# A change to a kernel

A Trainium2 kernel in raw Bass. Each change is traced through the code before it is run; then its result is given, and at the end why.

## The inputs

From the reference program:

~~~python
kernel_name = 'mk_conv_preact_d2_conv_nchw64_r2_6f18e0'
~~~

The reference program's inputs, by name, type and shape:

~~~text
x: float32 [8, 32, 80, 80]
L0_conv_w_off: float32 [18, 32, 3, 3]
L0_conv_b_off: float32 [18]
L0_conv_w_dcn: float32 [32, 32, 3, 3]
L0_conv_b_dcn: float32 [32]
L0_conv_gamma: float32 [32]
L0_conv_beta: float32 [32]
L0_conv_run_mean: float32 [32]
L0_conv_run_var: float32 [32]
L1_conv_w_om1: float32 [27, 32, 3, 3]
L1_conv_b_om1: float32 [27]
L1_conv_w_dcn1: float32 [32, 32, 3, 3]
L1_conv_bn1_g: float32 [32]
L1_conv_bn1_b: float32 [32]
L1_conv_bn1_m: float32 [32]
L1_conv_bn1_v: float32 [32]
L1_conv_w_om2: float32 [27, 32, 3, 3]
L1_conv_b_om2: float32 [27]
L1_conv_w_dcn2: float32 [32, 32, 3, 3]
L1_conv_bn2_g: float32 [32]
L1_conv_bn2_b: float32 [32]
L1_conv_bn2_m: float32 [32]
L1_conv_bn2_v: float32 [32]
~~~

## The kernel

This version passes the check below. Parts that the changes do not touch are left out, as marked.

~~~python
import numpy as np
import concourse.bass as bass
from concourse import mybir
from contextlib import ExitStack
from collections import namedtuple
B, C, H, W = 8, 32, 80, 80
HALVES, IMG = 2, 4
PAIRS = 4
P = IMG * C
R2 = 2 * C
TAPS, GROUPS, TPG = 9, 3, 3
PW = W + 2
LEAD = PW + 2
ITS, BT = 9, 6
LASTP = 108
ENTRIES = BT * (128 * (ITS - 1) + LASTP)
PADLEN = LEAD + ENTRIES + PW + 2
CORNERS = 4
ROW = CORNERS * C
TS = 16
TR, TC = 16, 8
TX = W // TC
NT = W // TS
TILES = NT * NT
UNITS = 4
IDXS = UNITS * TAPS
XL = 26 * 256
DENSE = 26
SH = 5
RUN = SH * R2
EDGE = 200
WENT = ENTRIES + EDGE
NTB = 3
GBUF = 3
TAPB = 3
PREP = 13
TENTS, TENTS_AT = 4, 8
REACH = 1.0
EPS = 1e-5
CHUNKS = 4
STRIPS, SROWS, SCOLS, SFIRST = 12, 4, 64, 16
WY = 10
# ... lines 43 to 49 stand in the diff
TAPW1 = WY1 * C
L0, C1, C2 = 0, 1, 2
NO = {L0: 18, C1: 27, C2: 27}
(P_BDCN, P_GAMMA, P_BETA, P_MEAN, P_VAR, P_G1, P_B1, P_M1, P_V1, P_G2, P_B2, P_M2, P_V2) = range(13)
NPAR = 13
Seg = namedtuple("Seg", "z kind s p first src dst table tiles")
Slot = namedtuple("Slot", "seg t0 dt q")
Step = namedtuple("Step", "seg t q u v po i n prep before closes ahead wg drain built")
Round = namedtuple("Round", "g s k u v built pairs")
ALL = tuple(range(TILES))
REST = tuple(t for t in ALL if t // NT in (0, 4) or t % NT == 4)
GATHERED = [tuple(t for t in ALL if p not in C1_ROWS or t % NT == 4
                  or not C1_ROWS[p][0] <= t // NT * TS < C1_ROWS[p][1]) for p in range(PAIRS)]
HALF_STRIPS = [(C1_ROWS[p][1] - C1_ROWS[p][0]) // 2 if p in C1_ROWS else 0 for p in range(PAIRS)]
def build_program(nc, x, w_off, b_off, w_dcn, par, ident_d, base_y_d, base_x_d, bbase_d, out):
    f32, i32, u32 = mybir.dt.float32, mybir.dt.int32, mybir.dt.uint32
    ALU, ACT = mybir.AluOpType, mybir.ActivationFunctionType
    xo = [nc.dram_tensor(f"xo{i}", (2, 2, TAPS, 128), f32, kind="Internal") for i in range(2)]
    xo1 = [nc.dram_tensor(f"xo1_{i}", (2, 2, TAPS, 128), f32, kind="Internal") for i in range(2)]
    x1 = nc.dram_tensor("x1", (P, H * PW), f32, kind="Internal").ap()
    wtabs = [nc.dram_tensor(f"wtab{h}", (2 * WENT, R2), f32, kind="Internal") for h in range(HALVES)]
    tables = [nc.dram_tensor(f"table{g}", (2 * ENTRIES, R2), f32, kind="Internal").ap() for g in range(2 * PAIRS)]
    ctx = ExitStack()
    with ctx:
        def sb(name, shape, dt=f32):
            return ctx.enter_context(nc.sbuf_tensor(name, shape, dt))
        def ps(name, shape):
            return ctx.enter_context(nc.psum_tensor(name, shape, f32))
        def sem(name):
            return ctx.enter_context(nc.semaphore(name))
        X = sb("X", [P, HALVES, XL])
        PADS = [sb(f"PAD{i}", [P, PADLEN]) for i in range(3)]
        PAD = [p[:, LEAD:] for p in PADS]
        XIN = PADS[1][:, 0:H * W]
        G = sb("G", [128, UNITS, TAPS, ROW])
        SUM = sb("SUM", [128, 2, TAPS, C])
        IDX = sb("IDX", [128, GBUF, IDXS], u32)
        W4 = sb("W4", [128, 2, IDXS, CORNERS])
        FMAX = sb("FMAX", [128, IDXS * 2])
        FLAG = sb("FLAG", [1, 1], i32)
        CHK = sb("CHK", [128, 2])
        MASK = sb("MASK", [128, UNITS, TAPS])
        Q = sb("Q", [128, IDXS, 2])
        QI = sb("QI", [128, IDXS, 2], i32)
        QF = sb("QF", [128, IDXS, 2])
        SIDE3 = sb("SIDES", [128, 8 * IDXS])
        SIDES = SIDE3[:, 0:6 * IDXS].rearrange("p (n two s) -> p n two s", two=2, s=3)
        GT = SIDE3[:, 6 * IDXS:8 * IDXS].rearrange("p (n two) -> p n two", two=2)
        SIDES_C2 = SIDE3[:, 0:4 * IDXS].rearrange("p (n two s) -> p n two s", two=2, s=2)
        GT_C2 = SIDE3[:, 0:2 * IDXS].rearrange("p (n two) -> p n two", two=2)
        WEIGHTS = [W4[:, 0], W4[:, 1], SIDE3[:, 4 * IDXS:8 * IDXS].rearrange("p (n s) -> p n s", s=CORNERS)]
        FLAT = sb("FLAT", [128, IDXS])
        OFFS = sb("OFFS", [128, 2, 128])
        SAMP = sb("SAMP", [TPG * C, 2, GROUPS, 128])
        T1 = sb("T1", [P, 2, 256])
        TB = [sb(f"TB{i}", [128, 2, BT * R2]) for i in range(NTB)]
        IDENT = sb("IDENT", [128, 128])
        BASE_Y = sb("BASE_Y", [128, NT * TAPS])
        BASE_X = sb("BASE_X", [128, 2 * NT * TAPS])
        BBASE = sb("BBASE", [128, IDXS])
        ARENA = sb("ARENA", [128, 8060])
        def arena(at, n):
            return ARENA[:, at:at + n]
        def offset_weights(at, s):
            return arena(at, TAPS * IMG * NO[s]).rearrange("p (k o) -> p k o", k=TAPS)
        WOFF = [offset_weights(0, L0), offset_weights(648, C1), offset_weights(7088, C2)]
        W9 = arena(1620, 648).rearrange("p (q n s) -> p q n s", q=2, n=IDXS)
        WIN = [arena(2268 + 1600 * i, 1600).rearrange("p (d f) -> p d f", d=SH) for i in range(2)]
        PROD = [arena(5468 + 864 * i, 864).rearrange("p (s c) -> p s c", s=9) for i in range(GROUPS)]
        TXF = [ARENA[0:W, 2304 * i:2304 * (i + 1)] for i in range(2)]
        TXB = [t.rearrange("p (b k n) -> p b k n", b=2, k=TAPS) for t in TXF]
        def spare(at, n, rows_=128):
            return PADS[1][0:rows_, 5120 + at:5120 + at + n]
        def lent(at, n, rows_=128):
            return X[0:rows_, 0, at:at + n]
        def lent_at(p):
            first, end = C1_ROWS[p]
            return 2 * C * (end - first + WY1 + 1)
        XT1 = {p: lent(0, lent_at(p), W).rearrange("p (b y c) -> p b y c", b=2, c=C) for p in C1_ROWS}
        TX1F = {p: [lent(lent_at(p) + 1152 * i, 1152, W) for i in range(2)] for p in C1_ROWS}
# ... lines 130 to 224 left out
        tx1_abs = sem("tx1_abs")
        tx1_ready = sem("tx1_ready")
        taps1 = sem("taps1")
# ... lines 228 to 257 left out
        GSEG = ([Seg(main, "g", C1, p, sum(len(t) for t in GATHERED[:p]), p // 2, (2, 0)[p // 2], p, GATHERED[p]) for p in range(PAIRS)]
# ... lines 259 to 268 left out
        def following(seg):
            if seg.kind == "c":
                return None
            line = DSEG if seg.kind == "d" else SSEG if seg.kind == "s" else GSEG if seg.z is main else FSEG[seg.p // 2]
            at = line.index(seg) + 1
            if at == len(line) or (seg.z is not main):
                return None
            return line[at]
        def columns(i):
            return LASTP if i == ITS - 1 else 128
        def rows(p):
            return slice(R2 * (p % 2), R2 * (p % 2) + R2)
        def rect(t):
            return (t // NT) * (TS * PW) + (t % NT) * TS
        def padded(buf, off):
            return PAD[buf][:, bass.ds(off, TS * PW)].rearrange("p (r c) -> p r c", c=PW)[:, :, 0:TS]
        def pad_tile(seg, t):
            rect2 = PADS[seg.dst][rows(seg.p), bass.ds(rect(tile(seg, t)) + LEAD + PW + 1, TS * PW)]
            return rect2.rearrange("p (r c) -> p r c", c=PW)[:, :, 0:TS].rearrange("p r (s c) -> p s r c", c=TC)
        def x_tile(seg, t):
            rect2 = X[rows(seg.p), seg.p // 2, bass.ds(rect(tile(seg, t)), TS * PW)]
            return rect2.rearrange("p (r c) -> p r c", c=PW)[:, :, 0:TS].rearrange("p r (s c) -> p s r c", c=TC)
        def strip_row(seg, t):
            return (C1_ROWS[seg.p][0] if seg.kind == "c" else SFIRST) + SROWS * t
        def half_out(seg, t):
            at = LEAD + (strip_row(seg, t // 2) + t % 2 * 2 + 1) * PW + 1
            return PADS[seg.dst][rows(seg.p), at:at + 2 * PW].rearrange("p (r c) -> p r c", c=PW)[:, :, 0:SCOLS]
        def column_groups(p):
            first, end = C1_ROWS[p]
            r0, r1 = first - 1 - BELOW1, end + 1 + WY1 - 1 - BELOW1
            return r0, [(r, min(8, r1 - r)) for r in range(r0, r1, 8)]
        def column_evacs(p, half):
            return sum((len(column_groups(j)[1]) + 1 - half) // 2 for j in C1_ROWS if j <= p)
        def x_strip(seg, t):
            at = strip_row(seg, t) * PW
            return X[rows(seg.p), seg.p // 2, at:at + SROWS * PW].rearrange("p (r c) -> p r c", c=PW)[:, :, 0:SCOLS]
        def strip4(ap):
            return ap.rearrange("p (r c) -> p r c", c=SCOLS)
        def x_flat(seg, t):
            return X[rows(seg.p), seg.p // 2, bass.ds(t * 256, 256)]
        def flat4(ap):
            return ap.rearrange("p (s r c) -> p s r c", s=2, c=TC)
        def x_rows(ps_, h, r0, r1):
            return X[ps_, h, 0:H * PW].rearrange("p (r c) -> p r c", c=PW)[:, r0:r1, 0:W]
        def interior(ps_, buf, r0, r1):
            return PADS[buf][ps_, LEAD + PW:LEAD + PW + H * PW].rearrange("p (r c) -> p r c", c=PW)[:, r0:r1, 1:1 + W]
        def past(n, least):
            return not (isinstance(n, int) and n < least)
        def out_slot(seg, po):
            return OUT[0][:, po * 256:(po + 1) * 256] if seg.z is main and seg.s == C2 else OUT[po][:, 0:256]
        def out_tile(seg, po):
            return out_slot(seg, po)[rows(seg.p), :]
        SETUP = 15
        NORM = 21
        def norm_mark(k):
            return SETUP + NORM * k + 18
        def tile(seg, t):
            return seg.tiles[t] if isinstance(t, int) else t
        def loop(eng, on, count, slots, n0, u0, v0):
            z = slots[0].seg.z
            assert len(slots) % 2 == 0
            for slot_ in slots:
                assert slot_.t0 + 2 + slot_.dt * (count - 1) < len(slot_.seg.tiles)
            with eng.Fori(0, count) as j:
                before = None
                for i, slot_ in enumerate(slots):
                    seg, t, k = slot_.seg, slot_.t0 + slot_.dt * j, len(slots) * j + i
                    n = n0 + k
                    u, v, po = u0 + k, v0 + UNITS * k, (u0 + i) % 2
                    prep = (seg, t + 2, slot_.q, n, seg.first + t + 2)
                    on.consume(Step(seg, t, slot_.q, u, v, po, seg.first + t, n, prep, before, i + 1 == len(slots), None, 0, False, 0))
                    before = (seg, t, u, po)
            k = count * len(slots)
            return n0 + k, u0 + k, v0 + UNITS * k
        def mix(on, c, kinds, gseg, at, dseg, at_d, cseg, at_c):
            before = None
            for i, kind in enumerate(kinds):
                seg = {"g": gseg, "d": dseg, "c": cseg}[kind]
                t = {"g": at, "d": at_d, "c": at_c}[kind] + kinds[:i].count(kind)
                prep = ahead = None
                if kind == "c":
                    if t % 2 and t + 1 < len(seg.tiles):
                        prep = (seg, t // 2 + 1, 0, c.n, seg.first // 2 + t // 2 + 1)
                else:
                    seg2, t2 = seg, t + 2
                    if t2 >= len(seg.tiles):
# ... lines 355 to 361 stand in the diff
                before = (seg, t, c.u, c.u % 2)
                c.n += prep is not None
                c.u += 1
                c.v += 2 if kind == "c" else UNITS
                if kind != "g":
                    c.wg += 6 if kind == "c" else 12
                    c.drain = kind == "c"
                if kind == "c":
                    c.half += 1
        def buffer_of(seg, t):
            if seg.tiles is REST:
                return slot(seg, t)
            return (seg.first + t) % 2
        def slots_of(kinds, gseg, at, dseg, at_d):
            res = []
            for i, kind in enumerate(kinds):
                k, dt = kinds[:i].count(kind), kinds.count(kind)
                seg, t = (dseg, at_d + k) if kind == "d" else (gseg, at + k)
                res.append(Slot(seg, t, dt, (seg.first + t) % 2))
            return res
        def builds(on, its, kb, seg, windows):
            for i in its:
                on.build_step(kb, i, seg, windows)
        KB = {("w", 0): 0, ("t", 0): 1, ("w", 1): 2}
        KB.update({("t", g): g + 2 for g in range(1, 2 * PAIRS)})
        KB_GENERAL = 2 * PAIRS + 2
        ENDS = {}
        class Count:
            def __init__(self):
                self.n = self.u = self.v = self.wg = self.half = self.built = 0
                self.drain = False
                self.pairs = 0
        def builds_of(on, c, its, kb, seg, windows):
            for i in its:
                on.build_step(kb, i, seg, windows, halves=c.half, upto=c.pairs)
            c.built += len(its)
        def schedule(eng, on):
            c = Count()
            on.norm(0, 0, None, XIN)
            builds_of(on, c, range(ITS), KB["w", 0], DSEG[0], True)
            for q in range(2):
                on.prepare(DSEG[0], q, q, q, q)
            c.n = 2
            mix(on, c, "d" * DENSE, None, 0, DSEG[0], 0, None, 0)
            on.norm(1, 0, 0, None, c.u)
            for q in range(2):
                on.prepare(GSEG[0], q, q, c.n + q, q)
            c.n += 2
            builds_of(on, c, range(ITS), KB["t", 0], GSEG[0], False)
            g, d = GSEG[0], DSEG[1]
            on.norm(2, 1, None, None)
            for k in range(2):
                builds_of(on, c, WBUILD[k], KB["w", 1], DSEG[2], True)
                mix(on, c, MIXED, g, 11 * k, d, 13 * k, None, 0)
            on.norm(3, 0, 1, None, c.u)
            on.spill()
            for k in range(2):
                mix(on, c, "g", g, 22 + k, None, 0, None, 0)
                builds_of(on, c, WBUILD[k], KB["t", 1], GSEG[1], False)
            mix(on, c, "g", g, 24, None, 0, None, 0)
            ENDS[0] = c.u
            for p in C1_ROWS:
                g, s = GSEG[p], CSEG[p]
                on.columns1(p, c.built, c.half)
                c.pairs = p
                on.prepare(s, 0, 0, c.n, s.first // 2)
                c.n += 1
                if p < PAIRS - 1:
                    mix(on, c, MIXED_C, g, 0, DSEG[p + 1], 0, s, 0)
# ... lines 431 to 439 stand in the diff
                        mix(on, c, "gcgc", g, 2 * k, None, 0, s, 2 * k)
                        builds_of(on, c, range(3 * k, 3 * k + 3), KB["t", PAIRS], GSEG[PAIRS], False)
                    mix(on, c, "gc" * 10 + "g", g, 6, None, 0, s, 6)
                ENDS[p] = c.u
            on.unlend(c.half)
            assert (c.n, c.u, c.v, c.wg, c.half) == (PREPS_C2, U_C2, V_C2, WG_C2, HALF)
            strips_and_tiles(on, c.n, c.u)
        def strips_and_tiles(on, n, u):
            on.calibrate(n)
            on.prepare(SSEG[0], 0, 0, n, 0)
            n += 1
            built = ITS * (KB["t", PAIRS] + 1)
            on.columns(0, built, 0)
            on.first_strip()
            for p in range(PAIRS):
                g, s = GSEG[PAIRS + p], SSEG[p]
                before = None
                for k in range(STRIPS):
                    if k == 2 and p:
                        on.pair_done(p - 1)
                    now = Round(g, s, k, u, V_C2 + UNITS * (u - U_C2), built, p + 1)
                    sprep = next_strip(s, k, n)
                    n += sprep is not None
                    gprep = next_gathered(g, k, n)
                    n += gprep is not None
                    on.round_(now, before, sprep, gprep, k == STRIPS - 1)
                    before, u = now, u + 2
                    if p + 1 < PAIRS and k < ITS:
                        if k == 0:
                            on.finished(ENDS[p + 1])
                        on.build_step(KB["t", PAIRS + p + 1], k, GSEG[PAIRS + p + 1], False, s.first + k + 1, p + 1)
                        built += 1
                if p + 1 < PAIRS:
                    on.columns(p + 1, built, s.first + STRIPS)
                else:
                    on.check(s.first + STRIPS)
                gprep = next_gathered(g, STRIPS, n)
                on.consume(Step(g, STRIPS, slot(g, STRIPS), u, V_C2 + UNITS * (u - U_C2), u % 2, g.first + STRIPS, n, gprep, None, True, None, 0, False, 0))
                n, u = n + (gprep is not None), u + 1
            on.pair_done(PAIRS - 1)
        def slot(g, t):
            return (g.first + t - C1_TILES) % GBUF
        def next_gathered(seg, t, n):
            t += 2
            if t >= len(seg.tiles):
                t, seg = t - len(seg.tiles), following(seg)
            return seg and (seg, t, slot(seg, t), n, seg.first + t)
        def next_strip(seg, t, n):
            t += 1
            if t >= STRIPS:
                t, seg = 0, following(seg)
            return seg and (seg, t, t % 2, n, seg.first + t)
        def paired(seg, t):
            return seg.z is main and isinstance(t, int)
        def turned(seg, t):
            m_out = 2 * NO[seg.s]
            each = 64 if paired(seg, t) else m_out
            return OFFT[:, 0:2 * each].rearrange("p (tt r) -> p tt r", tt=2)[:, :, 0:m_out].rearrange("p tt (im o) -> p tt im o", im=2)
        def unit(now, b, kind):
            return now.v + 2 * b + kind
        def strip_unit(b):
            return b // 2 * 2 + 1 - b % 2
        def general_path(eng, on):
            k = 6
            on.restore()
            for h in range(HALVES):
                n = u = 0
                for i, seg in enumerate(FSEG[h]):
                    if i == 0:
                        on.norm(k, h, None, None)
                        k += 1
                    if seg.s == C1:
                        on.norm(k, h, seg.p % 2, None, u, seg.z)
                        k += 1
                    if seg.s == C2:
                        on.finished(u, seg.z)
                    builds(on, range(ITS), KB_GENERAL + 6 * h + i, seg, False)
                    for q in range(2):
                        on.prepare(seg, q, (seg.first + q) % 2, n + q, seg.first + q)
                    n += 2
# ... lines 520 to 546 left out
        def _(sp):
# ... lines 548 to 585 left out
            def windows_ready(h):
                for k in range(NTB):
                    sp.wait_ge(stored[k], 16 * ITS // NTB * (KB["w", h] + 1))
# ... lines 589 to 715 left out
        def _(pool):
# ... lines 717 to 728 left out
            def gather_segment(seg, kb):
                for k in range(NTB):
                    pool.wait_ge(stored[k], 16 * ITS // NTB * (kb + 1))
                count, bufs = len(seg.tiles), GBUF if seg.tiles is REST else 2
                first = buffer_of(seg, 0)
                with pool.Fori(0, count // bufs) as j:
                    for i in range(bufs):
                        gather_tile(seg, seg.first + i + bufs * j, (first + i) % bufs)
                assert count % bufs == 1
                gather_tile(seg, seg.first + count - 1, (first + count - 1) % bufs)
# ... lines 739 to 748 left out
            for g, seg in enumerate(GSEG):
                gather_segment(seg, KB["t", g])
# ... lines 751 to 756 left out
        def _(pe):
            class on:
# ... lines 759 to 797 left out
                def columns1(p, built, halves):
# ... lines 799 to 805 left out
                    for j, (row, count) in enumerate(groups):
                        pe.wait_ge(xt1_evac[j % 2], start[j % 2] + j // 2)
                        for r in range(count):
# ... lines 809 to 974 left out
                def calibrate(n):
                    pe.wait_ge(main.out_read, U_C2 + 2)
                    pe.wait_ge(weighted1, 18 * HALF)
                    for e in tb_evac:
                        pe.wait_ge(e, ITS * (KB["t", PAIRS] + 1))
# ... lines 980 to 1048 left out
                def round_(now, before, sprep, gprep, closes):
                    masks = min(now.g.first + now.k + 2, GSEG[-1].first + len(REST))
# ... lines 1051 to 1096 left out
        def _(act):
            class on:
# ... lines 1099 to 1123 left out
                def columns1(p, built, halves):
# ... lines 1125 to 1128 left out
                    for j, (row, count) in list(enumerate(groups))[0::2]:
                        act.wait_ge(xt1_psum, start + j + 1)
                        nc.scalar.activation(XT1[p][:, :, row - r0:row - r0 + count, :],
                                             BTP[0][0:W, 0:count * R2].rearrange("p (y b c) -> p b y c", y=count, b=2), ACT.Copy).then_inc(xt1_evac[0], 1)
                def tents1(seg, t):
                    h = seg.first + t
                    for im in range(2):
                        tx = TX1F[seg.p][im]
                        act.wait_ge(tx1_loaded[im], 16 * (h + 1))
                        nc.scalar.activation(tx, tx, ACT.Abs, bias=NEGP1).then_inc(tx1_abs, 1)
                        act.wait_ge(tx1_abs, 2 * h + im + 1)
                        nc.scalar.activation(tx, tx, ACT.Relu, bias=ONE1, scale=-1.0).then_inc(tx1_ready, 1)
# ... lines 1141 to 1224 left out
                    ps_ = rows(seg.p)
                    act.wait_ge(main.pre_gelu, now.u + kind - U_C2 + 1)
                    nc.scalar.activation(T1[ps_, po], T1[ps_, po], ACT.Gelu).then_inc(main.out_read, 1)
                def residuals(now):
                    g, s, k, u = now.g, now.s, now.k, now.u
                    ps_, h = rows(g.p), g.p // 2
                    act.wait_ge(main.tile_done, u + 1)
                    nc.scalar.activation(flat4(T1[ps_, u % 2]), x_tile(g, k), ACT.Identity,
                                         bias=GN2[ps_, h:h + 1], scale=GNS[ps_, h:h + 1]).then_inc(main.ident_ready, 1)
                    act.wait_ge(main.tile_done, u + 2)
                    nc.scalar.activation(strip4(T1[ps_, (u + 1) % 2]), x_strip(s, k), ACT.Identity,
                                         bias=GN2[ps_, h:h + 1], scale=GNS[ps_, h:h + 1]).then_inc(main.ident_ready, 1)
                def round_(now, before, sprep, gprep, closes):
                    si = now.s.first + now.k
                    if before:
                        on.take_samples(before, UNITS - 1)
                    on.tents(si, 1)
                    if sprep:
                        on.offsets(*sprep)
                    if before:
                        on.gelu(before, 0)
                    on.take_samples(now, 0)
                    if sprep:
                        on.mask(*sprep)
                    if before:
                        on.gelu(before, 1)
                    on.take_samples(now, 1)
                    if sprep:
                        on.tents(si + 1, 0)
                    if gprep:
                        on.offsets(*gprep)
                    on.take_samples(now, 2)
                    on.residuals(now)
                    if gprep:
                        on.mask(*gprep)
                    if closes:
                        on.take_samples(now, UNITS - 1)
                        on.gelu(now, 0)
                        on.gelu(now, 1)
                def pair_done(p):
                    pass
                def restore():
                    pass
                def dense_done(u):
                    pass
                def consume(step):
                    seg, t, u, po, prep = step.seg, step.t, step.u, step.po, step.prep
                    z, s, ps_, h = seg.z, seg.s, rows(seg.p), seg.p // 2
                    if s == C2:
                        act.wait_ge(z.tile_done, u + 1)
                        nc.scalar.activation(flat4(T1[ps_, po]), x_tile(seg, t), ACT.Identity,
                                             bias=GN2[ps_, h:h + 1], scale=GNS[ps_, h:h + 1]).then_inc(z.ident_ready, 1)
                    for b in range(UNITS):
                        act.wait_ge(z.reduced, UNITS * step.i + b + 1 + 2)
                        on.samples(step, b)
                        if prep and b == 2:
                            on.offsets(*prep)
                        if step.ahead and b == 1:
                            on.tents1(*step.ahead)
                    if s == C2:
                        act.wait_ge(z.pre_gelu, c2_count(seg, t, u) + 1)
                        nc.scalar.activation(T1[ps_, po], T1[ps_, po], ACT.Gelu).then_inc(z.out_read, 1)
                    else:
                        on.finish(step)
                    if prep:
                        on.mask(*prep)
                def consume_dense(step):
                    prep = step.prep
                    for b in range(UNITS):
                        act.wait_ge(prod_used, step.wg + 3 * b + 3 + GROUPS)
                        on.samples(step, b)
                        if prep and b == 0:
                            on.offsets(*prep)
                        if prep and b == 1:
                            on.take_offsets(*prep)
                    on.finish(step)
                def consume_half(step):
                    prep = step.prep
                    for im in range(2):
                        act.wait_ge(prod_used, step.wg + 3 * im + 3 + GROUPS)
# ... lines 1305 to 1310 stand in the diff
                def check(strips):
                    pass
            for z in pipes:
                act.sem_inc(z.samp_ready, 2)
                act.sem_inc(z.out_read, 2)
            act.wait_ge(setup_v, 3)
            nc.scalar.activation(TMP[:, :], TMP[:, :], ACT.Sqrt).then_inc(setup_s, 1)
            schedule(act, on)
            if_past_reach(act, lambda: general_path(act, on))
        @block.vector
        def _(dve):
            done = [0]
            def step(ins):
                done[0] += 1
                ins.then_inc(setup_v, 1)
                dve.wait_ge(setup_v, done[0])
            def mask_count(seg, md):
                if seg.z is main:
                    return md
                return md - TILES * (seg.p % 2 + 1)
            class on:
                def norm(k, h, half, src, u=None, z=main):
                    assert done[0] == SETUP + NORM * k
                    ps_ = slice(0, P) if half is None else slice(half * R2, half * R2 + R2)
                    if u is not None:
                        dve.wait_ge(z.tile_done, u + 2)
                    elif k == 2:
                        dve.wait_ge(x_loaded, 16 * HALVES)
                    elif z is not main or k > 5:
                        dve.wait_ge(x_reloaded, 16 * HALVES)
                    for c in range(16):
                        if src is not None:
                            if c % (16 // CHUNKS) == 0:
                                dve.wait_ge(x_first[c // (16 // CHUNKS)], 16)
                            v = src[:, c * 400:(c + 1) * 400]
                        else:
                            v = x_rows(ps_, h, 5 * c, 5 * c + 5)
                        step(nc.vector.bn_stats(out=STATS[ps_, c, :], in_=v))
                    step(nc.vector.bn_aggr(out=MV[ps_, :], in_=STATS[ps_, :, :]))
                    step(nc.vector.tensor_scalar(MV[ps_, 1:2], MV[ps_, 1:2], EPS, None, ALU.add))
                    dve.wait_ge(setup_s, k + 2)
                    step(nc.vector.reciprocal(GNS[ps_, h:h + 1], MV[ps_, 1:2]))
                    step(nc.vector.scalar_tensor_tensor(out=GNB[ps_, h:h + 1], in0=MV[ps_, 0:1], scalar=-1.0,
                                                        in1=GNS[ps_, h:h + 1], op0=ALU.mult, op1=ALU.mult))
                    step(nc.vector.tensor_tensor(out=GN2[ps_, h:h + 1], in0=GNB[ps_, h:h + 1], in1=SHF[ps_, 2:3], op=ALU.add))
                    if k == 2:
                        dve.wait_ge(pads_zeroed, 2)
                    src = x_rows(ps_, h, H // 2, H) if src is None else src[:, H * W // 2:].rearrange("p (r c) -> p r c", c=W)
                    nc.vector.tensor_scalar(interior(ps_, h, H // 2, H), src,
                                            GNS[ps_, h:h + 1], GNB[ps_, h:h + 1], ALU.mult, ALU.add).then_inc(normed_v, 1)
                    dve.wait_ge(normed_v, k + 1)
                    dve.wait_ge(normed_s, k + 1)
                def finished(u, z=main):
                    pass
                def ended(seg, u):
                    dve.wait_ge(seg.z.tile_done, u + 2)
                def build_step(kb, i, seg, windows, strips=0, pairs=0, halves=0, upto=0):
                    m = ITS * kb + i
                    to, block_ = table_block(1, i, windows)
                    dve.wait_ge(tb_psum, 2 * m + 2)
                    if m >= NTB:
                        dve.wait_ge(stored[i % NTB], 16 * (m // NTB))
                    nc.vector.tensor_copy(to, block_).then_inc(tb_evac[1], 1)
                def spill():
                    dve.wait_ge(x_spilled, 16)
                    nc.vector.memset(ONE1, 1.0)
                    for w in range(WY1):
                        nc.vector.memset(IOTA1[:, w:w + 1], float(w))
                    nc.vector.memset(COLUMN1[:, 128:256], 0.0)
                    nc.vector.tensor_copy(BELOW_ROW1, BASE_Y[:, 0:1])
                    for c in range(TC):
                        nc.vector.tensor_scalar(STEPS1[:, c:SCOLS:TC], BASE_X[96:98, 0:SCOLS // TC * TAPS:TAPS], float(c), None, ALU.add)
                    last = nc.vector.scalar_tensor_tensor(out=NEGP1, in0=BASE_Y[0:W, 0:1], scalar=-float(TC), in1=BASE_X[0:W, 0:1],
                                                          op0=ALU.mult, op1=ALU.subtract)
                    last.then_inc(const1_ready, 1)
                    dve.wait_ge(const1_ready, 1)
                    nc.vector.tensor_scalar(BELOW_ROW1, BELOW_ROW1, float(SCOLS // TC), float(BELOW1), ALU.is_ge, ALU.add)
                    first, second = IDENT[96:98, 96:97], IDENT[96:98, 97:98]
                    nc.vector.tensor_scalar(COLUMN1[:, 0:128].rearrange("p (r c) -> p r c", r=2),
                                            STEPS1.unsqueeze(1).to_broadcast([2, 2, SCOLS]), first, second, ALU.mult, ALU.add)
# ... lines 1391 to 1408 left out
                def columns1(p, built, halves):
# ... lines 1410 to 1413 left out
                    for j, (row, count) in list(enumerate(groups))[1::2]:
                        dve.wait_ge(xt1_psum, start + j + 1)
                        nc.vector.tensor_copy(XT1[p][:, :, row - r0:row - r0 + count, :],
                                              BTP[1][0:W, 0:count * R2].rearrange("p (y b c) -> p b y c", y=count, b=2)).then_inc(xt1_evac[1], 1)
# ... lines 1418 to 1846 left out
~~~

## The check

Each version is built for the chip and then run in the instruction-level simulator with its race detector on. The run must end, and the outputs must be finite and agree with the reference within bounds. A version can fail by a data race, a semaphore race, a deadlock, NaN or inf, wrong values, a read of memory that it has not written, or a refusal by the build. The simulator fills memory that was never written with NaN and refuses most reads of bytes that still belong to an earlier tile.

## Change 1, to the kernel above

~~~diff
--- before.py
+++ after.py
@@ -43,7 +43,7 @@
 TAPW = WY * C
 MARGIN, LOWEST, HIGHEST = 3.5, -14, 6
 MIXED = ("gd" * 4 + "gdd") * 2 + "gd"
-MIXED_C = ("gddgddgc" * 2) * 3 + "gdd"
+MIXED_C = "gdd" + "gdgddgdd" + "gdgddgdd" + "gdgdd" + "gdgddgdd" + "gdgdd" + "gdgdd"
 WBUILD = range(0, 5), range(5, 9)
 C1_ROWS = {1: (32, 48), 2: (32, 48), 3: (32, 64)}
 WY1, BELOW1 = 15, 6
@@ -355,7 +355,7 @@
                         seg2, t2 = following(seg), t2 - len(seg.tiles)
                     prep = seg2 and (seg2, t2, buffer_of(seg2, t2), c.n, seg2.first + t2)
                 if kinds[i + 1:i + 2] == "c":
-                    ahead = (cseg, at_c + kinds[:i].count("c"))
+                    ahead = (cseg, at_c + kinds[:i + 1].count("c"))
                 step = Step(seg, t, buffer_of(seg, t), c.u, c.v, c.u % 2, seg.first + t, c.n, prep, before, i + 1 == len(kinds),
                             ahead, c.wg, c.drain, c.built)
                 {"g": on.consume, "d": on.consume_dense, "c": on.consume_half}[kind](step)
@@ -431,9 +431,10 @@
                     if p == 2:
                         on.dense_done(c.u)
                     on.norm(3 + p, (p + 1) // 2, (p + 1) % 2, None, c.u)
-                    for k in range(2):
-                        mix(on, c, "gc", g, 19 + k, None, 0, s, 6 + k)
-                        builds_of(on, c, WBUILD[k], KB["t", p + 1], GSEG[p + 1], False)
+                    for k in range(3):
+                        mix(on, c, "gcc", g, 16 + k, None, 0, s, 2 * k)
+                        builds_of(on, c, range(3 * k, 3 * k + 3), KB["t", p + 1], GSEG[p + 1], False)
+                    mix(on, c, "gcgc", g, 19, None, 0, s, 6)
                 else:
                     on.finished(ENDS[0])
                     for k in range(3):
@@ -1305,6 +1306,8 @@
                         on.samples(step, im)
                         if prep and im == 0:
                             on.offsets(*prep)
+                    if step.ahead:
+                        on.tents1(*step.ahead)
                     if prep:
                         on.mask(*prep)
                     on.finish(step)
~~~

### Trace

1. Hunks in order.
 - `MIXED_C`: a new string with no "c"; it alters the order of g and d tiles.
 - `mix`: `ahead` counts `kinds[:i + 1]` instead of `kinds[:i]`.
 - `schedule`, p = 1 and 2: two "gc" mixes (builds of 5 and 4) become three "gcc" mixes (builds of 3 each) plus a final "gcgc" without builds.
 - Activation engine `consume_half`: `on.tents1(*step.ahead)` after both samples, before `mask` and `finish`. It touches TX1F, `tx1_loaded`, `tx1_abs`, `tx1_ready`.

2. Tile counts. The old string held six "gddgddgc" and one "gdd": g = 18+1 = 19, d = 24+2 = 26, c = 6. The new pieces give g = 1+3+3+2+3+2+2 = 16 and d = 2+5+5+3+5+3+3 = 26, c = 0. `DENSE = 26`, so the dense segment is still whole.

3. The rest of a pair. "gcc" at `16 + k` and `2 * k`, k = 0, 1, 2, runs g 16, 17, 18 and c (0,1), (2,3), (4,5). "gcgc" at 19 and 6 runs g 19, 20 and c 6, 7. `GATHERED[1]` drops the four tiles of tile row 2 outside column 4: 25 - 4 = 21. `HALF_STRIPS` for (32, 48) is 8. Both segments end exactly; p = 2 has the same rows. Builds are range(0,3), (3,6), (6,9), nine in all, equal to `ITS`.

4. Totals checked by `assert (c.n, c.u, c.v, c.wg, c.half) == ...`. The multiset of steps is unchanged. Preps of c occur where `t % 2 and t + 1 < len(seg.tiles)`: t = 1, 3, 5, three as before. The g preps at t = 19, 20 go to `following(seg)`, as before. So n, u, v, wg and half arrive at the same sums, and the assertion holds.

5. Does `ahead` name the right half-strip? In "gcc", i = 0 is "g": `kinds[:1]` has no c, so `at_c`. At i = 1, "c": `kinds[:2]` has one, so `at_c + 1`, the next half. With the old slice it would have been `at_c`, a repeat. At i = 2 no kind follows, so None. In "gcgc", i = 0 gives 6, i = 1 precedes a g and gives None, i = 2 gives 7. In p = 3, "gc" * 10 has every ahead on a g, where both slices agree.

6. Does every half get exactly one `tents1`? p = 1: halves 0, 2, 4, 6, 7 from a g (`step.ahead and b == 1`), and 1, 3, 5 from the new call. They are issued 0, 1, 2, ... in order. `tents1` waits `tx1_loaded[im]` for 16*(h+1) and `tx1_abs` for 2h+im+1; with h running up by one those values meet exactly the increments of that half. For h = 1, im = 0 the wait is 3 after the third Abs. `tx1_ready` likewise counts two per half.

7. Are the offsets of half h+1 there before the in-c `tents1`? The new call occurs only at even t (0, 2, 4), where the next half belongs to the same strip, `t // 2`. Strip 0 is prepared by `on.prepare(s, 0, ...)`; strips 1 and 2 by the odd halves 1 and 3, whole steps earlier. At even t `prep` is None, so the call does not wait behind an own `mask`. The offset dependency is met.

8. Could the Activation engine block itself? In c(h), it waits `prod_used` at wg+3*im+6, then `tx1_loaded` of half h+1, then `finish`. If the tensor engine leaves the last unit of c(h) to the start of c(h+1), where it may need `tx1_ready` of h+1, then tents must precede `finish`; the new lines are placed so. The opposite hazard is a load of h+1 that needs `finish(h)`. TX1F is overwritten only after its readers; the named signal for that is `taps1`. The lines of the loading queue are left out, so whether its loads are keyed to a c step or to `step.ahead` is not shown. No printed line makes the load depend on `finish`.

9. A g directly after an odd c: c(1) prepares strip 1, builds follow, then g 17 asks for half 2 at b = 1. The p = 3 loop already runs "gcgc" plus three builds, then g with `ahead` of half 2; the order of those streams is the same. In c(1), `offsets` and `mask` still come before the next g's tents on the Activation queue.

10. Adjacent c steps: `po = c.u % 2` alternates, so OUT slots differ. `wg` rises by 6 per c, so c(1) waits for wg+6 with its own base. `drain` becomes True for the second c; the old "gc", "gc" tail already passed True to c(7), since g does not change `c.drain`. `before` being a c is new to a c step, but the tuple carries seg, t, u and po. The tensor and vector `consume_half` bodies are left out.

11. `norm(3 + p, (p+1)//2, (p+1)%2)` now runs before all c of the pair. For p = 1 it reads X half 1 and writes PADS[1] rows 0:64; `GSEG[1]` has source 0 and destination 2. For p = 2 it writes PADS[1] rows 64:128, while that pair's rows are 0:64. XT1 and TX1F lie in X half 0. The norm's wait is `tile_done` at `c.u + 2`, with `c.u` now just past the last dense tile, so the dense output is complete.

12. Builds no longer separate c(7) from `columns1(p + 1, ...)`. Is XT1 overwritten while taps of c(7) read it? The Activation and vector copies wait on `xt1_psum`, incremented by tensor transposes issued after those taps; the Trainium skill says matmuls start and complete in program order, which orders TX1F and XT1 reads too. For the BTP banks `columns1` receives `c.half` = 8 and `c.built`; its first waits are left out.

13. `dense_done(c.u)` at p = 2 now precedes eight c steps rather than two. All eight c of p = 3 already followed it, so nothing that c steps need may be released there.

14. Weighing: counts, segment ends, tent order, strip readiness and totals all agree. No printed line gives a fault. The riskiest access is the in-c tent write over TX1F for half h+1; `act.wait_ge(tx1_loaded[im], 16 * (h + 1))` closes it. The remaining risk is a hang or bank race in the unprinted tensor, vector or loading `consume_half` for adjacent c steps. A pass is forecast.

Verdict before the run: it passes the check (chance of passing: 71 in 100).

### Result

The version passed the check. It also gave the right result on a Trainium2 chip.

## Why change 1 passed

A near version failed with a data race:

~~~text
RaceCondition: Single-core race (core 0)
READ(X) without proper synchronization with prior op WRITE(X) that updates tx1_loaded0 to 32, but this READ only waited on tx1_loaded0 >= 16. The prior op is SDMA packets on HWDGE queue of SP (qSPDynamicHW) engines 0,1,2,3,4,5,6,7,8,9,10,11,12,13,14,15 (#240 on engine 0).
Prior Instruction I-537 :  SP DMACopy wait:S[taps1]>=9 out=[dt.float32@X_set+2048:[[13312, 80], [1, 1152]]] in=[dt.float32@xo1_0_set+2304:[[0, 80], [1, 1152]]] queue=qSPDynamicHW mode=Copy oob_is_err=True cce_op=AluOpType.bypass single_packet=False ant_dge_precooked=True  update:S[tx1_loaded0]+=16
[cut]
~~~

From that version to this one:

~~~diff
--- before.py
+++ after.py
@@ -356,5 +356,5 @@
                     prep = seg2 and (seg2, t2, buffer_of(seg2, t2), c.n, seg2.first + t2)
                 if kinds[i + 1:i + 2] == "c":
-                    ahead = (cseg, at_c + kinds[:i].count("c"))
+                    ahead = (cseg, at_c + kinds[:i + 1].count("c"))
                 step = Step(seg, t, buffer_of(seg, t), c.u, c.v, c.u % 2, seg.first + t, c.n, prep, before, i + 1 == len(kinds),
                             ahead, c.wg, c.drain, c.built)
~~~

The riskiest place is the first "c" of "gcc", which must prepare the tents of the second. `ahead = (cseg, at_c + kinds[:i + 1].count("c"))` counts the current "c", so at i = 1 of the first mix it names half 1. `tents1` then waits `16 * (h + 1)` = 32 on `tx1_loaded`.

The near version's `kinds[:i]` counts no "c" there and names half 0 again. Its wait is 16, already met by half 0's load.

I-537 is half 1's load into the same buffer: its address X+2048 equals `lent_at(1)` = 2*32*(16+15+1) = 2048, with 80 partitions of 1152, so the target is `TX1F[1][0]`. It waits for `taps1` >= 9 and raises `tx1_loaded0` to 32. The message faults a READ that waited only for 16. That READ is likely the repeated `ACT.Abs` of half 0; the message does not name its instruction.

Half 1 would have had no `tents1` call of its own. The rule, from the code and the message, is that a reader must be ordered after the load whose bytes it reads, and a wait that the previous load's count already meets does not order it. The simulator run passed, and the chip run gave the right result.

The trace in hindsight. The forecast was right. Step 5 decided it: the old slice gives "`at_c`, a repeat", and step 6 ties each half to its own load count.

Step 13 is false in "All eight c of p = 3": rows (32, 64) give (64 - 32) // 2 = 16 halves, and the loop runs 6 + 10 = 16. Step 12's "`c.half` = 8" holds for pair 2's call only; pair 3's call receives 16.

Step 14's "closes it" falls short: the near version has the same `tx1_loaded` wait and raced, so the slice is what makes `h` right.

Steps 8, 10 and 12 leaned on left-out lines. The passing run settles their doubts about the loads, adjacent half-strips and banks for this program, and the near message shows a load waiting on `taps1`.

To carry over. When a look-ahead call moves into a step of the same kind it counts, run the index by hand at that step and check that the semaphore count it yields belongs to the next load, since a wait for the previous load's count is already met.
